# A change to a kernel

A Trainium2 kernel in raw Bass for eight cores. Each change is traced through the code before it is run; then its result is given, and at the end why.

## The inputs

From the reference program:

~~~python
kernel_name = 'mk_macaron_d1_jaxref_1024_bb3f45'
def setup_inputs(seed: int = 0):
    np.random.seed(seed)
    _w = jnp.asarray
    def _L0_attn_setup():
        import jax, jax.numpy as jnp
        import numpy as np
        B, S, E, H = (4, 4096, 1024, 16)
        D = E // H
        def _xavier(key, out_f, in_f):
            lim = float(np.sqrt(6.0 / (in_f + out_f)))
            return jax.random.uniform(key, (out_f, in_f), jnp.float32, -lim, lim)
        def _feature_map(t):
            return jax.nn.elu(t) + 1.0
        key = jax.random.key(seed)
        ks = jax.random.split(key, 9)
        x = jax.random.normal(ks[0], (B, S, E), jnp.float32)
        Wq = _xavier(ks[1], E, E)
        Wk = _xavier(ks[2], E, E)
        Wv = _xavier(ks[3], E, E)
        Wo = _xavier(ks[4], E, E)
        bq = jnp.zeros((E,), jnp.float32)
        bk = jnp.zeros((E,), jnp.float32)
        bv = jnp.zeros((E,), jnp.float32)
        bo = jnp.zeros((E,), jnp.float32)
        return {'x': x, 'Wq': Wq, 'bq': bq, 'Wk': Wk, 'bk': bk, 'Wv': Wv, 'bv': bv, 'Wo': Wo, 'bo': bo}
    _L0_attn_in = _L0_attn_setup()
    def _L0_ffn_setup():
        import jax, jax.numpy as jnp
        import numpy as np
        DIM = 1024
        MOE_HID = 512
        SHARED_HID = 2048
        N_EXPERTS = 16
        TOP_K = 2
        NORM_TOPK_PROB = True
        key = jax.random.key(seed)
        ks = jax.random.split(key, 9)
        s = 0.02
        x = jax.random.normal(ks[0], (2, 1024, DIM), dtype=jnp.float32)
        Wg = jax.random.normal(ks[1], (N_EXPERTS, DIM), dtype=jnp.float32) * s
        We_gate = jax.random.normal(ks[2], (N_EXPERTS, MOE_HID, DIM), dtype=jnp.float32) * s
        We_up = jax.random.normal(ks[3], (N_EXPERTS, MOE_HID, DIM), dtype=jnp.float32) * s
        We_down = jax.random.normal(ks[4], (N_EXPERTS, DIM, MOE_HID), dtype=jnp.float32) * s
        Ws_gate = jax.random.normal(ks[5], (SHARED_HID, DIM), dtype=jnp.float32) * s
        Ws_up = jax.random.normal(ks[6], (SHARED_HID, DIM), dtype=jnp.float32) * s
        Ws_down = jax.random.normal(ks[7], (DIM, SHARED_HID), dtype=jnp.float32) * s
        Wsg = jax.random.normal(ks[8], (1, DIM), dtype=jnp.float32) * s
        return {'x': x, 'Wg': Wg, 'We_gate': We_gate, 'We_up': We_up, 'We_down': We_down, 'Ws_gate': Ws_gate, 'Ws_up': Ws_up, 'Ws_down': Ws_down, 'Wsg': Wsg}
    _L0_ffn_in = _L0_ffn_setup()
    _d = {
        "L0_attn_x": _L0_attn_in["x"],
        "L0_attn_Wq": _L0_attn_in["Wq"],
        "L0_attn_bq": _L0_attn_in["bq"],
        "L0_attn_Wk": _L0_attn_in["Wk"],
        "L0_attn_bk": _L0_attn_in["bk"],
        "L0_attn_Wv": _L0_attn_in["Wv"],
        "L0_attn_bv": _L0_attn_in["bv"],
        "L0_attn_Wo": _L0_attn_in["Wo"],
        "L0_attn_bo": _L0_attn_in["bo"],
        "L0_ffn_Wg": _L0_ffn_in["Wg"],
        "L0_ffn_We_gate": _L0_ffn_in["We_gate"],
        "L0_ffn_We_up": _L0_ffn_in["We_up"],
        "L0_ffn_We_down": _L0_ffn_in["We_down"],
        "L0_ffn_Ws_gate": _L0_ffn_in["Ws_gate"],
        "L0_ffn_Ws_up": _L0_ffn_in["Ws_up"],
        "L0_ffn_Ws_down": _L0_ffn_in["Ws_down"],
        "L0_ffn_Wsg": _L0_ffn_in["Wsg"],
    }
    _x0 = _d["L0_attn_x"]
    _d["L0_attn_x"] = jax.random.normal(jax.random.fold_in(jax.random.key(seed), 1), (8, 2048, 1024), dtype=_x0.dtype)
    del _x0
    return _d
~~~

## The kernel

This version passes the check below. Parts that the changes do not touch are left out, as marked.

~~~python
import numpy as np
from contextlib import ExitStack
import concourse.bass as bass
import concourse.mybir as mybir
from concourse.bass_utils import run_bass_kernel_spmd
F32 = mybir.dt.float32
BF16 = mybir.dt.bfloat16
I32 = mybir.dt.int32
AF = mybir.ActivationFunctionType
ALU = mybir.AluOpType
AX = mybir.AxisListType
D = 1024
T = 2048
NTT = T // 128
NC = D // 128
NEXP = 16
HID = 512
SHID = 2048
NSTR = 3
NR = 48
PER = NR // NSTR
# ... lines 22 to 69 stand in the diff
    Wa = nc.dram_tensor("Wa", [4, 128, NC * D], F32, kind="ExternalInput")
    bq_c = nc.dram_tensor("bq_c", [128, NC], F32, kind="ExternalInput")
    b_r = nc.dram_tensor("b_r", [3, D], F32, kind="ExternalInput")
    wg_c = nc.dram_tensor("wg_c", [128, NC * 17], F32, kind="ExternalInput")
    We = [nc.dram_tensor(f"We{c}", [NEXP * 128, 4096], F32, kind="ExternalInput") for c in range(3)]
# ... lines 75 to 80 stand in the diff
        def sb(name, shape, dtype, at=None):
            n = int(np.prod(shape[1:])) * (2 if dtype == BF16 else 4)
            off = top[0] if at is None else at
            if at is None:
                top[0] = off + (n + 31) // 32 * 32
            return nc.alloc_sbuf_tensor_at(name, shape, dtype, offset=off)
        def sem(name):
            return ctx.enter_context(nc.semaphore(name))
        x_sb = sb("x_sb", [128, NTT, D], F32)
        xnT = sb("xnT", [128, NC, T], BF16)
        o_w3 = top[0]
        wst = [sb(f"wst{s}", [128, 3, 4096], BF16) for s in range(NSTR)]
        o_sl = top[0]
        slab = sb("slab", [128, 3, 2048], BF16)
        o_hts = top[0]
        hTs = sb("hTs", [128, 2, 2, 512], BF16)
        o_sg = top[0]
        sg = sb("sg", [128, 2, 512], BF16)
        o_y = top[0]
# ... lines 100 to 105 stand in the diff
        hT_r = sb("hT_r", [128, 4, 128], BF16)
        ident = sb("ident", [128, 128], BF16)
# ... lines 108 to 119 left out
        wts = sb("wts", [128, 3, NTT], F32)
# ... lines 121 to 131 left out
        den = sb("den", [128, 2, 16], F32)
        KVb = sb("KVb", [128, 8, 130], BF16)
# ... lines 134 to 142 stand in the diff
        wk = sb("wk", [128, NC, D], BF16, o_w3 + 49152)
        bk2 = sb("bk2", [2, D], BF16, o_sl)
# ... lines 145 to 166 left out
        pb = [ctx.enter_context(nc.psum_tensor(f"pb{i}", [128, 512], F32)) for i in range(8)]
        pT6 = pb[6][:, :].bitcast(BF16)
        pT7 = pb[7][:, :].bitcast(BF16)
# ... lines 170 to 173 left out
        s_w = [[sem(f"w{s}{c}_loaded") for c in range(3)] for s in range(NSTR)]
        s_sl = [sem(f"slab_loaded{c}") for c in range(3)]
# ... lines 176 to 185 stand in the diff
        p_xg = sem("rows_zeroed")
# ... lines 187 to 191 left out
        e_g = sem("gate_mm")
        e_u = sem("up_mm")
        e_h = sem("h_transposed")
        e_d = sem("down_mm")
# ... lines 196 to 222 left out
        d_h = sem("h_done")
        d_ht = sem("hT_copied")
        d_ad = sem("x_plus_shared")
        d_c0 = sem("x_plus_first")
        d_cb = sem("x_plus_second")
# ... lines 228 to 239 left out
        def lg_ap(bank, b):
            return pb[bank][:, b * 68:(b + 1) * 68]
        def lg_bank(f, b):
            return 6 if f == FFN2 and b < 2 else 7
        def sw(f, k):
            return 16 * (f * PER + k // NSTR + 1)
# ... lines 246 to 256 stand in the diff
                i = l * NTT + t
# ... lines 258 to 273 left out
            def rank(f):
# ... lines 275 to 291 left out
            def aux(f, n, j):
                for kind, a in AUX[f].get((n, j), []):
                    if kind == "ln":
                        ln_tile(LN_F1 if f == FFN1 else LN_F2, a)
                    elif kind == "lg":
                        logits(f, a)
                    elif kind == "rank":
                        rank(f)
# ... lines 300 to 307 stand in the diff
                    e.wait_ge(s_ga[slot(k)], 16 * (f * 12 + k // 4 + 1))
                    for kc in range(NC):
                        m = e.transpose(pT6[:, kc * 128:(kc + 1) * 128], xg[slot(k)][:, kc * 128:(kc + 1) * 128],
# ... lines 311 to 319 stand in the diff
                    for kc in range(4):
                        m = e.transpose(pT7[:, kc * 128:(kc + 1) * 128], h_r[:, kc * 128:(kc + 1) * 128],
# ... lines 322 to 350 stand in the diff
                                     wst[a % NSTR][:, 2, kc * 1024 + o * 512: kc * 1024 + o * 512 + 512],
                                     start=(kc == 0), stop=(kc == 3))
                    m.then_inc(e_d, 1)
# ... lines 354 to 374 stand in the diff
                            if b == 0 and hc == 0:
                                slab_in(f, a, 0)
                            e.wait_ge(a_sg, i + hc)
                            for kc in range(NC):
                                m = e.matmul(pb[0][:, :], w[:, 0, kc * 256 + hc * 128: kc * 256 + hc * 128 + 128],
                                             xcol(kc, b * 512, 512), start=(kc == 0), stop=(kc == NC - 1))
                            m.then_inc(e_g, 1)
# ... lines 382 to 387 left out
                            e.wait_ge(d_h, i + hc)
# ... lines 389 to 391 left out
                            m.then_inc(e_u, 1)
# ... lines 393 to 397 left out
                    else:
                        e.wait_ge(a_xt, f * NR + a + 1)
                        e.wait_ge(s_w[a % NSTR][0], sw(f, a))
# ... lines 401 to 405 left out
                        m.then_inc(e_g, 1)
                        h_T(f, n)
                        down_s(f, n - 1, 0, 4)
                        e.wait_ge(s_w[a % NSTR][1], sw(f, a))
                        e.wait_ge(d_h, i)
# ... lines 411 to 414 left out
                        m.then_inc(e_u, 1)
# ... lines 416 to 425 left out
            e.wait_ge(a_sg, N_G)
            e.wait_ge(d_h, N_G)
            e.wait_ge(a_y, 2 * NR)
            e.wait_ge(d_ad, 256)
            e.wait_ge(d_ht, NR)
# ... lines 431 to 540 left out
        def _(e):
# ... lines 542 to 568 left out
            def aux(f, n, j):
                for kind, a in AUX[f].get((n, j), []):
                    if kind == "ln":
                        ln_copy(LN_F1 if f == FFN1 else LN_F2, a)
            def silu(i):
                e.wait_ge(e_g, i + 1)
                if i >= 2:
# ... lines 576 to 593 stand in the diff
                        aux(f, n, 1)
# ... lines 595 to 598 left out
                        if n in LG_UNIT[f]:
                            tanh_z(f, LG_UNIT[f][n])
                        if a == 1 and b == 0:
                            tanh_d(f)
                    if f == FFN1 and kind == "S" and a == 0 and b < 2:
                        std(LN_F1, b + 2)
                        for t in range(4 * b + 8, 4 * b + 12):
                            norm(LN_F1, t)
# ... lines 607 to 614 stand in the diff
                    if f == FFN1 and kind == "S" and a == 7 and b == 3:
# ... lines 616 to 618 left out
                    if kind == "R":
                        y_copy(f, n - 1)
            for t in range(NTT):
                e.dma_start(x_sb[:, t, :], x_in[t * 128:(t + 1) * 128, :]).then_inc(s_x[t], 16)
# ... lines 623 to 635 left out
            for t in range(NTT):
                for n in range(2):
# ... lines 638 to 641 left out
                    else:
                        e.wait_ge(d_h, N_G)
                    e.activation(ek[:, n, :], pb[n][:, :], AF.Exp, bias=neg1[:, :]).then_inc(a_ek, 1)
                for n in range(2):
# ... lines 646 to 648 left out
                    e.activation(Vp[t % 2][:, 8 * n:8 * n + 8, 0:64],
                                 pb[2 + n][:, :].rearrange("p (h c) -> p h c", c=64), AF.Copy).then_inc(a_v, 1)
# ... lines 651 to 656 left out
            def q_act(i):
# ... lines 658 to 664 left out
                e.activation(eq[:, i % 2, :], pb[i % 2][:, :], AF.Exp, bias=bqs[:, qc:qc + 1]).then_inc(a_eq, 1)
                e.activation(rq[:, i % 2, :], pb[i % 2][:, :], AF.Relu, bias=bqs[:, qc:qc + 1]).then_inc(a_rq, 1)
# ... lines 667 to 689 left out
        def _(e):
            def stats(l, t):
# ... lines 692 to 694 left out
                if l == LN_AT:
                    e.wait_ge(d_cb, t + 1)
# ... lines 697 to 700 left out
                for c in range(2):
                    e.bn_stats(bst[:, t % 4, 6 * c:6 * c + 6], x_sb[:, t, c * 512:(c + 1) * 512]).then_inc(d_st, 1)
# ... lines 703 to 723 left out
            def sig(f, b):
                e.wait_ge(a_tz, f * 4 + b + 1)
                if f:
                    e.wait_ge(d_ad, 256)
                e.tensor_scalar(wts[:, 2, 4 * b:4 * b + 4], thz[:, 4 * b:4 * b + 4], 0.25, 0.25,
                                op0=ALU.mult, op1=ALU.add).then_inc(d_sig, 1)
# ... lines 730 to 750 left out
            def top_second(f):
# ... lines 752 to 763 left out
                e.tensor_tensor(M[:, :, :], oh1[:, :, :], oh2[:, :, :], op=ALU.add).then_inc(d_g, 1)
# ... lines 765 to 767 left out
            cnt, end, st = gv[:, 3, :], gv[:, 0, :], gv[:, 1, :]
# ... lines 769 to 772 left out
            def weight_rows(f):
# ... lines 774 to 779 left out
                e.tensor_scalar(cnt, cnt, BIG, None, op0=ALU.add).then_inc(d_g, 1)
                e.wait_ge(d_g, g + 15)
                e.tensor_scalar(cnt, cnt, BIG, 1.0, op0=ALU.subtract, op1=ALU.max).then_inc(d_g, 1)
# ... lines 783 to 788 left out
                e.scalar_tensor_tensor(st, cnt, -1.0, end, op0=ALU.mult, op1=ALU.add).then_inc(d_g, 1)
                e.tensor_tensor(cmp[:, :, :], bass.AP(gv, 0, [[64, 128], [0, 48], [1, 16]]),
                                bass.AP(io48, 0, [[48, 128], [1, 48], [0, 16]]), op=ALU.is_le).then_inc(d_g, 1)
# ... lines 792 to 794 left out
                e.tensor_scalar(wf, ej, 128.0, pcol[:, :], op0=ALU.mult, op1=ALU.add).then_inc(d_g, 1)
                e.tensor_tensor(m3[:, :, 1:16], e3[:, :, 1:16], e3[:, :, 0:15], op=ALU.is_equal).then_inc(d_g, 1)
                e.wait_ge(d_g, g + 23)
                e.scalar_tensor_tensor(w3[:, :, 1:16], m3[:, :, 1:16], 4096.0, w3[:, :, 1:16],
                                       op0=ALU.mult, op1=ALU.add).then_inc(d_g, 1)
                e.wait_ge(d_g, g + 24)
                if f:
                    e.wait_ge(s_w[2][2], 256)
                e.tensor_copy(wli[:, :], wf).then_inc(d_g, 1)
            def slots(f):
# ... lines 805 to 807 left out
                e.scalar_tensor_tensor(gt2[:, :, :], bass.AP(gv, 16, [[64, 128], [0, 16], [1, 16]]), 128.0, rkp,
                                       op0=ALU.mult, op1=ALU.add).then_inc(d_g, 1)
# ... lines 810 to 817 left out
            def split_slots(f):
                g = f * NGATE
                e.wait_ge(d_g, g + 30)
                e.tensor_scalar(tl, sl, 1.0 / 128, -0.49609375, op0=ALU.mult, op1=ALU.add).then_inc(d_g, 1)
                e.wait_ge(d_g, g + 31)
                e.tensor_scalar(tl, tl, BIG, None, op0=ALU.add).then_inc(d_g, 1)
# ... lines 824 to 826 left out
                e.scalar_tensor_tensor(rr, tl, -128.0, sl, op0=ALU.mult, op1=ALU.add).then_inc(d_g, 1)
                e.wait_ge(a_td, f + 1)
                if f:
                    e.wait_ge(d_cb, NTT)
                e.tensor_scalar(wts[:, 0, :], thd[:, :], 0.25, 0.25, op0=ALU.mult, op1=ALU.add).then_inc(d_g, 1)
                e.tensor_scalar(wts[:, 1, :], thd[:, :], -0.25, 0.25, op0=ALU.mult, op1=ALU.add).then_inc(d_g, 1)
            def tile_hot(f):
# ... lines 834 to 837 left out
                e.tensor_tensor(Bf[:, :, 2, :], bass.AP(io48, 0, [[48, 128], [0, 32], [1, 48]]),
                                bass.AP(gs, 32, [[96, 128], [1, 32], [0, 48]]), op=ALU.is_equal).then_inc(d_g, 1)
# ... lines 840 to 855 left out
            def indices(f):
# ... lines 857 to 860 left out
                e.tensor_copy(ixs[:, :, :].rearrange("p a j -> p (a j)"), pb[7][:, 0:144]).then_inc(d_g, 1)
# ... lines 862 to 866 left out
                e.scalar_tensor_tensor(tk, tk, -128.0, em, op0=ALU.add, op1=ALU.add).then_inc(d_g, 1)
# ... lines 868 to 872 left out
                e.scalar_tensor_tensor(em, ixs[:, 2, :], 2048.0, tk, op0=ALU.mult, op1=ALU.add).then_inc(d_g, 1)
# ... lines 874 to 917 stand in the diff
                            e.wait_ge(d_at, 8 * b + 8)
                            e.wait_ge(a_xn, 2 * NTT + 4 * b + 4)
                        else:
# ... lines 921 to 954 stand in the diff
                        add_shared(f, n - 1, 0, 4)
# ... lines 956 to 959 left out
                    if n in LG_UNIT[f] and not (f == FFN2 and LG_UNIT[f][n] == 2):
# ... lines 961 to 972 left out
                    if n in LG_UNIT[f]:
                        sig(f, LG_UNIT[f][n])
                    if f == FFN1 and a == 0 and b < 2:
                        for t in range(4 * b + 8, 4 * b + 12):
                            stats(LN_F1, t)
# ... lines 978 to 983 stand in the diff
                    stats(LN_F1, t)
                scales(LN_F1, b)
            ffn(FFN1)
            for t in range(NTT):
                for n in range(2):
# ... lines 989 to 992 left out
                    else:
                        e.wait_ge(e_d, N_D)
# ... lines 995 to 1009 left out
            def q_feat(i):
# ... lines 1011 to 1014 left out
                if blk < 2 and qc == 0:
                    e.wait_ge(d_cb, NTT)
                e.scalar_tensor_tensor(QT[blk % 2][:, qc, :], eq[:, i % 2, :], 1.0, rq[:, i % 2, :],
                                       op0=ALU.min, op1=ALU.add).then_inc(d_q, 1)
            for i in range(NC):
                q_feat(i)
            for t in range(NTT):
# ... lines 1022 to 1040 left out
                if t:
                    for n in range(2):
                        xs = x_sb[:, t - 1, n * 512:(n + 1) * 512]
                        e.wait_ge(e_wo, 2 * (t - 1) + n + 1)
                        e.tensor_tensor(xs, xs, pb[(5, 7)[n]][:, :], op=ALU.add).then_inc(d_at, 1)
# ... lines 1046 to 1048 left out
                if t in (10, 14):
                    logits_copy(FFN2, (t - 10) // 4)
                    sig(FFN2, (t - 10) // 4)
            for n in range(2):
                xs = x_sb[:, NTT - 1, n * 512:(n + 1) * 512]
                e.wait_ge(e_wo, 2 * (NTT - 1) + n + 1)
                e.tensor_tensor(xs, xs, pb[(5, 7)[n]][:, :], op=ALU.add).then_inc(d_at, 1)
# ... lines 1056 to 1063 stand in the diff
            r_x = e.to_reg(T - 1)
            r_y = e.to_reg(2 * T - 1)
            def shared(dst, sems, g, c):
                e.dma_start(dst[:, c, :], Ws[g * 128:(g + 1) * 128, c * 2048:(c + 1) * 2048]).then_inc(sems[c], 16)
            e.dma_start(wg[:, :, :].rearrange("p c g -> p (c g)"), wg_c[:, :]).then_inc(s_wg, 16)
            shared(slab, s_sl, 0, 0)
# ... lines 1070 to 1094 left out
            shared(slab, s_sl, 0, 2)
            e.wait_ge(s_x[13], 16)
            for c in range(3):
                shared(slab1, s_sl1, 1, c)
# ... lines 1099 to 1109 stand in the diff
                j = (k % NSTR) * PER + k // NSTR
                if k >= 4:
                    e.wait_ge(e_x, f * NR + k - 3)
                e.indirect_dma_start(
                    out=xg[slot(k)][:, :], out_offset=None, in_=xnd[:, :],
                    in_offset=bass.IndirectOffsetOnAxis(ap=gat[:, j:j + 1], axis=0),
                    bounds_check=r_x, oob_is_err=False).then_inc(s_ga[slot(k)], 16)
            def scatter(f, k):
                j = (k % NSTR) * PER + k // NSTR
                e.wait_ge(a_y, f * 2 * NR + 2 * k + 2)
                e.indirect_dma_start(
                    out=ypair[:, :], out_offset=bass.IndirectOffsetOnAxis(ap=sca[:, j:j + 1], axis=0),
                    in_=y[k % 3][:, :], in_offset=None,
                    bounds_check=r_y, oob_is_err=False).then_inc(s_sc[k % 3], 16)
            def paced(f, k, c):
                m = 3 * k + c - 3
# ... lines 1126 to 1147 stand in the diff
                        e.wait_ge(d_g, f * NGATE + G_IX)
                        for j in range(4):
                            e.memset(xg[j][:, :], 0.0).then_inc(p_xg, 1)
                        e.wait_ge(p_xg, 4 * (f + 1))
# ... lines 1152 to 1158 stand in the diff
                    if kind == "R":
                        if a + 4 < NR:
                            gather(f, a + 4)
                        if a + NSTR < NR:
                            e.wait_ge(e_g, i + 1)
                            paced(f, a + NSTR, 0)
                            weights(f, a + NSTR, 0)
# ... lines 1166 to 1178 stand in the diff
                e.wait_ge(e_d, N_D)
                e.memset(bk2[:, :], 1.0).then_inc(p_at, 1)
                for j in range(2):
                    e.memset(Vp[j][:, :, 64:65], 1.0).then_inc(p_at, 1)
                e.wait_ge(p_at, 3)
# ... lines 1184 to 1205 stand in the diff
        @block.sync
        def _(e):
# ... lines 1208 to 1211 left out
            def load_pair(f, t):
                if t == 0:
                    for j in range(3):
# ... lines 1215 to 1238 stand in the diff
def _stage(inputs):
# ... lines 1240 to 1250 left out
    We = []
    for k in ("gate", "up", "down"):
        w = arr(f"L0_ffn_We_{k}")
        We.append(c(np.concatenate([rows(w[i]) for i in range(NEXP)], 0)))
# ... lines 1255 to 1257 left out
    shared = {"Wa": Wa, "bq_c": bq, "b_r": b_r, "wg_c": wg, "We0": We[0], "We1": We[1], "We2": We[2], "Ws": Ws}
# ... lines 1259 to 1271 left out
~~~

## The check

Each version is built for the chip and then run in the instruction-level simulator with its race detector on. The run must end, and the outputs must be finite and agree with the reference within bounds. A version can fail by a data race, a semaphore race, a deadlock, NaN or inf, wrong values, a read of memory that it has not written, or a refusal by the build. The simulator fills memory that was never written with NaN and refuses most reads of bytes that still belong to an earlier tile.

## Change 1, to the kernel above

~~~diff
--- before.py
+++ after.py
@@ -22,48 +22,70 @@
 LN_EPS = 1e-5
 Z_EPS = 1e-6
 FFN1, FFN2 = 0, 1
+NYP = (6, 8)
 LN_F1, LN_AT, LN_F2 = 0, 1, 2
 SCRATCH = 4096
-def unit_order():
-    marks = "SSSS SSSS SS RRSRRSRRR SRSRRSRRSRRR SRSRRSRRSRRR SRRSRRRSRRRSRRRR SRRSRRRSRRRSRRRRR SSSS".replace(" ", "")
-    u = []
-    for m in marks:
-        if m == "S":
-            i = sum(v[0] == "S" for v in u)
-            u.append(("S", i // 4, i % 4))
-        else:
-            u.append(("R", sum(v[0] == "R" for v in u), 0))
-    return u
-UNITS = unit_order()
-NU = len(UNITS)
-N_G = sum(2 if u[0] == "S" else 1 for u in UNITS)
-N_D = sum(8 if u[0] == "S" else 2 for u in UNITS)
-G0, D0, S0 = [], [], []
-R_UNIT, S_UNIT = {}, {}
-CONS = []
-for _n, _u in enumerate(UNITS):
-    G0.append((G0[-1] + (2 if UNITS[_n - 1][0] == "S" else 1)) if _n else 0)
-    D0.append((D0[-1] + (8 if UNITS[_n - 1][0] == "S" else 2)) if _n else 0)
-    S0.append((S0[-1] + (1 if UNITS[_n - 1][0] == "S" else 0)) if _n else 0)
-    if _u[0] == "S":
-        S_UNIT[_u[1], _u[2]] = _n
-        CONS += [("add", S0[_n] * 8 + o + 1) for o in range(8)]
-    else:
-        R_UNIT[_u[1]] = _n
-        CONS += [("y", _u[1] * 2 + o + 1) for o in range(2)]
+class Plan:
+    def __init__(self, lead, tail):
+        self.units = []
+        for m in lead.replace(" ", ""):
+            if m == "S":
+                i = sum(u[0] == "S" for u in self.units)
+                self.units.append(("S", i // 4, i % 4))
+            else:
+                self.units.append(("R", sum(u[0] == "R" for u in self.units), 0))
+        self.units += [("S", g, b) for g, b in tail]
+        self.S = {(u[1], u[2]): n for n, u in enumerate(self.units) if u[0] == "S"}
+        self.R = {u[1]: n for n, u in enumerate(self.units) if u[0] == "R"}
+        self.first = {self.S[7, b]: self.S[6, b] for b in range(4)} if len(tail) == 8 else {}
+        self.G0, self.D0, self.A0, self.hslot, self.cons = [], [], [], [], []
+        g = d = a = i = 0
+        for n, u in enumerate(self.units):
+            self.G0.append(g)
+            self.D0.append(d)
+            self.A0.append(a)
+            self.hslot.append(i % 2)
+            g += 2 if u[0] == "S" else 1
+            i += u[0] == "S"
+            if u[0] == "R":
+                self.cons += [("y", u[1] * 2 + o + 1) for o in range(2)]
+                d += 2
+            elif n not in self.first.values():
+                self.cons += [("add", a + o + 1) for o in range(8)]
+                d += 8
+                a += 8
+        if len(tail) == 8:
+            for n, u in enumerate(self.units):
+                if u[0] == "S" and u[1] >= 6:
+                    self.hslot[n] = {(6, 0): 0, (6, 1): 1, (7, 0): 2, (7, 1): 3,
+                                     (6, 2): 0, (7, 2): 2, (6, 3): 1, (7, 3): 3}[u[1], u[2]]
+        self.n_g, self.n_d = g, d
+P = [Plan("SSSS SSSS SS RRSRRSRRR SRSRRSRRSRRR SRSRRSRRSRRR SRRSRRRSRRRSRRRR SRRSRRRSRRRSRRRRR",
+          [(7, 0), (7, 1), (7, 2), (7, 3)]),
+     Plan("SSSS SSSS SS RRS RRRS RRRS RRRS RRRS RRRS RRRS RRRS RRRS RRRS RRRS RRRS RRRRS RRRRS RRRRR",
+          [(6, 0), (6, 1), (7, 0), (7, 1), (6, 2), (7, 2), (6, 3), (7, 3)])]
+NU = len(P[0].units)
+N_G = P[0].n_g
+N_D = P[0].n_d
+COMBINE = [
+    {(P[0].S[7, 2], 2): [0], (P[0].S[7, 2], 4): [1], (P[0].S[7, 3], 2): [2], (P[0].S[7, 3], 4): [3]},
+    {(P[1].S[7, 0], 4): [0], (P[1].S[7, 1], 2): [1], (P[1].S[7, 1], 4): [2, 3], (P[1].S[6, 2], 2): [4],
+     (P[1].S[6, 2], 4): [5, 6], (P[1].S[7, 2], 4): [7, 8], (P[1].S[6, 3], 2): [9], (P[1].S[6, 3], 4): [10, 11],
+     (P[1].S[7, 3], 4): [12, 13]},
+]
 AUX = {
-    FFN1: {(S_UNIT[0, b], 0): [("lg", b)] for b in range(4)},
-    FFN2: {(S_UNIT[0, 0], 0): [("ln", 10)], (S_UNIT[0, 0], 1): [("ln", 11)], (S_UNIT[0, 0], 2): [("lg", 2)],
-           **{(S_UNIT[0, 1], j): [("ln", 12 + j)] for j in range(4)},
-           (S_UNIT[0, 2], 0): [("lg", 3)]},
+    FFN1: {(P[0].S[0, b], 0): [("lg", b)] for b in range(4)},
+    FFN2: {(P[1].S[0, 0], 0): [("ln", 10)], (P[1].S[0, 0], 1): [("ln", 11)], (P[1].S[0, 0], 2): [("lg", 2)],
+           **{(P[1].S[0, 1], j): [("ln", 12 + j)] for j in range(4)},
+           (P[1].S[0, 2], 0): [("lg", 3)]},
 }
 for _b in range(3):
     for _j in range(4):
-        AUX[FFN1].setdefault((S_UNIT[0, _b], _j), []).append(("ln", 4 * _b + 4 + _j))
+        AUX[FFN1].setdefault((P[0].S[0, _b], _j), []).append(("ln", 4 * _b + 4 + _j))
 for _f in (FFN1, FFN2):
-    AUX[_f][S_UNIT[1, 0], 3] = [("rank", 0)]
-    AUX[_f][S_UNIT[1, 3], 1] = [("idx", 0)]
-LG_UNIT = {FFN1: {S_UNIT[0, b]: b for b in range(4)}, FFN2: {S_UNIT[0, 0]: 2, S_UNIT[0, 2]: 3}}
+    AUX[_f][P[_f].S[1, 0], 3] = [("rank", 0)]
+    AUX[_f][P[_f].S[1, 3], 1] = [("idx", 0)]
+LG_UNIT = {FFN1: {P[0].S[0, b]: b for b in range(4)}, FFN2: {P[1].S[0, 0]: 2, P[1].S[0, 2]: 3}}
 def build():
     nc = bass.Bass("TRN2", target_bir_lowering=False, dynamic_dma_scratch_size=SCRATCH)
     x_in = nc.dram_tensor("x_in", [T, D], F32, kind="ExternalInput")
@@ -75,6 +97,7 @@
     Ws = nc.dram_tensor("Ws", [8 * 128, 6144], F32, kind="ExternalInput")
     out = nc.dram_tensor("out", [T, D], F32, kind="ExternalOutput")
     xnd = nc.dram_tensor("xnd", [T, D], BF16)
+    Wb = [nc.dram_tensor(f"Wb{c}", [NEXP * 128, 4096], BF16) for c in range(3)]
     ypair = nc.dram_tensor("ypair", [2 * T, D], F32)
     with ExitStack() as ctx:
         top = [(nc.sbuf_base + 31) // 32 * 32]
@@ -100,6 +123,7 @@
         y = [sb(f"y{j}", [128, D], F32) for j in range(3)]
         o_xg = top[0]
         xg = [sb(f"xg{j}", [128, D], BF16) for j in range(4)]
+        o_xt = top[0]
         xgT = sb("xgT", [128, 2, NC, 128], BF16)
         o_h = top[0]
         h_r = sb("h_r", [128, 512], BF16)
@@ -134,9 +158,11 @@
         L17 = sb("L17", [128, NTT, 17], F32)
         o_w2 = o_w3 + 2 * 24576
         slab1 = sb("slab1", [128, 3, 2048], BF16, o_w2)
+        hTx = sb("hTx", [128, 2, 2, 512], BF16, o_xt)
         xn = [sb(f"xn{j}", [128, D], BF16, o_y + 2048 * j) for j in range(4)]
         yp = [sb(f"yp{j}", [128, 2, D], F32, at) for j, at in enumerate(
-            (o_xg, o_w2 + 16384, o_w3, o_w3 + 8192, o_w3 + 16384, o_w3 + 24576))]
+            (o_xg, o_w2 + 16384, o_w3, o_w3 + 8192, o_w3 + 16384, o_w3 + 24576,
+             o_w3 + 32768, o_w3 + 40960))]
         wo = sb("wo", [128, NC, D], BF16, o_w3)
         wq = sb("wq", [128, NC, D], BF16, o_w3 + 16384)
         wv = sb("wv", [128, NC, D], BF16, o_w3 + 32768)
@@ -176,10 +202,11 @@
         s_sl1 = [sem(f"slab1_loaded{c}") for c in range(3)]
         s_ga = [sem(f"rows_gathered{j}") for j in range(4)]
         s_sc = [sem(f"y_scattered{j}") for j in range(3)]
-        s_yp = [sem(f"ypair_loaded{j}") for j in range(6)]
+        s_yp = [sem(f"ypair_loaded{j}") for j in range(8)]
         s_wa = [sem(f"attn_w_loaded{j}") for j in range(4)]
         s_bk = [sem("k_bias_loaded"), sem("v_bias_loaded")]
         s_bo = sem("o_bias_loaded")
+        s_ct = [sem(f"w_cast{c}") for c in range(3)]
         s_out = [sem(f"out_stored{j}") for j in range(2)]
         p_set = sem("pool_consts")
         p_at = sem("attn_rows_set")
@@ -246,11 +273,14 @@
         def sl_count(f, g):
             return 16 * (f * 7 + (1 if g == 0 else g))
         def yp_count(f, t):
-            return f * (3 if t % 6 < 4 else 2) + t // 6 + 1
+            return t // 6 + 1 if f == FFN1 else (0 if t % 8 > 5 else 3 if t % 8 < 4 else 2) + t // 8 + 1
         def slot(j):
             return j % 4
-        def bc(ap_t, fs, off, dims):
-            return bass.AP(ap_t, off, [[fs, 128]] + dims)
+        def slab_of(f, g):
+            return slab1 if g == 1 or (f == FFN2 and g == 7) else slab
+        def hid(f, n, hc):
+            j = P[f].hslot[n]
+            return hTs[:, j, hc, :] if j < 2 else hTx[:, j - 2, hc, :]
         @block.tensor
         def _(e):
             def ln_tile(l, t):
@@ -300,8 +330,8 @@
                     else:
                         invert(f)
             def rows_T(f, n):
-                if n + 1 < NU and UNITS[n + 1][0] == "R":
-                    k = UNITS[n + 1][1]
+                if n + 1 < NU and P[f].units[n + 1][0] == "R":
+                    k = P[f].units[n + 1][1]
                     if k == 0:
                         e.wait_ge(a_ln, (NTT if f == FFN1 else 3 * NTT))
                     e.wait_ge(a_xt, f * NR + k)
@@ -311,9 +341,9 @@
                                         ident[:, :])
                     m.then_inc(e_x, 1)
             def h_T(f, n):
-                if n and UNITS[n - 1][0] == "R":
-                    k = UNITS[n - 1][1]
-                    e.wait_ge(d_h, f * N_G + G0[n - 1] + 1)
+                if n and P[f].units[n - 1][0] == "R":
+                    k = P[f].units[n - 1][1]
+                    e.wait_ge(d_h, f * N_G + P[f].G0[n - 1] + 1)
                     e.wait_ge(d_ht, f * NR + k)
                     if k == 0:
                         e.wait_ge(d_g, f * NGATE + 44)
@@ -322,29 +352,32 @@
                                         ident[:, :])
                     m.then_inc(e_h, 1)
             def down_s(f, n, o0, o1):
-                if n < 0 or UNITS[n][0] != "S":
+                if n < 0 or P[f].units[n][0] != "S" or n in P[f].first.values():
                     return
-                w = slab1 if UNITS[n][1] == 1 else slab
-                sp = S0[n] % 2
-                e.wait_ge(d_h, f * N_G + G0[n] + 2)
-                if UNITS[n][2] == 0:
-                    slab_in(f, UNITS[n][1], 2)
+                parts = [P[f].first[n], n] if n in P[f].first else [n]
+                e.wait_ge(d_h, f * N_G + P[f].G0[n] + 2)
+                for p in parts:
+                    if P[f].units[p][2] == 0:
+                        slab_in(f, P[f].units[p][1], 2)
                 for o in range(o0, o1):
-                    q = D0[n] + o
+                    q = P[f].D0[n] + o
                     drained(f, q)
-                    for hc in range(2):
-                        m = e.matmul(pb[2 + q % 4][:, :], hTs[:, sp, hc, (o // 2) * 128:(o // 2) * 128 + 128],
-                                     w[:, 2, hc * 1024 + (o % 2) * 512: hc * 1024 + (o % 2) * 512 + 512],
-                                     start=(hc == 0), stop=(hc == 1))
+                    for i, p in enumerate(parts):
+                        w = slab_of(f, P[f].units[p][1])
+                        for hc in range(2):
+                            m = e.matmul(pb[2 + q % 4][:, :],
+                                         hid(f, p, hc)[:, (o // 2) * 128:(o // 2) * 128 + 128],
+                                         w[:, 2, hc * 1024 + (o % 2) * 512: hc * 1024 + (o % 2) * 512 + 512],
+                                         start=(i + hc == 0), stop=(p == n and hc == 1))
                     m.then_inc(e_d, 1)
             def down_r(f, n):
-                if n < 0 or UNITS[n][0] != "R":
+                if n < 0 or P[f].units[n][0] != "R":
                     return
-                a = UNITS[n][1]
+                a = P[f].units[n][1]
                 e.wait_ge(d_ht, f * NR + a + 1)
                 e.wait_ge(s_w[a % NSTR][2], sw(f, a))
                 for o in range(2):
-                    q = D0[n] + o
+                    q = P[f].D0[n] + o
                     drained(f, q)
                     for kc in range(4):
                         m = e.matmul(pb[2 + q % 4][:, :], hT_r[:, kc, :],
@@ -354,21 +387,23 @@
             def slab_in(f, g, c):
                 if g == 1:
                     e.wait_ge(s_sl1[c], 16 * (f + 1))
+                elif f == FFN2 and g == 7:
+                    e.wait_ge(s_sl1[c], 48)
                 else:
                     e.wait_ge(s_sl[c], sl_count(f, g))
             def drained(f, q):
                 if q >= 4:
-                    who, cnt = CONS[q - 4]
+                    who, cnt = P[f].cons[q - 4]
                     if who == "add":
                         e.wait_ge(d_ad, f * 256 + cnt)
                     else:
                         e.wait_ge(a_y, f * 2 * NR + cnt)
             def ffn(f):
                 l = LN_F1 if f == FFN1 else LN_F2
-                for n, (kind, a, b) in enumerate(UNITS):
-                    i = f * N_G + G0[n]
+                for n, (kind, a, b) in enumerate(P[f].units):
+                    i = f * N_G + P[f].G0[n]
                     if kind == "S":
-                        w = slab1 if a == 1 else slab
+                        w = slab_of(f, a)
                         if a == 0:
                             e.wait_ge(a_ln, l * NTT + 4 * b + 4)
                         for hc in range(2):
@@ -576,18 +611,18 @@
                     e.wait_ge(d_h, i - 1)
                 e.activation(sg[:, i % 2, :], pb[0][:, :], AF.Silu).then_inc(a_sg, 1)
             def y_copy(f, n):
-                if n >= 0 and UNITS[n][0] == "R":
-                    k = UNITS[n][1]
+                if n >= 0 and P[f].units[n][0] == "R":
+                    k = P[f].units[n][1]
                     if k >= 3:
                         e.wait_ge(s_sc[k % 3], 16 * (f * 16 + k // 3))
                     for o in range(2):
-                        q = D0[n] + o
+                        q = P[f].D0[n] + o
                         e.wait_ge(e_d, f * N_D + q + 1)
                         e.activation(y[k % 3][:, o * 512:(o + 1) * 512], pb[2 + q % 4][:, :],
                                      AF.Copy).then_inc(a_y, 1)
             def ffn(f):
-                for n, (kind, a, b) in enumerate(UNITS):
-                    i = f * N_G + G0[n]
+                for n, (kind, a, b) in enumerate(P[f].units):
+                    i = f * N_G + P[f].G0[n]
                     silu(i)
                     aux(f, n, 0)
                     if kind == "S":
@@ -607,8 +642,8 @@
                     if f == FFN2 and kind == "S" and a == 0 and b == 0:
                         for t in range(12, 16):
                             norm(LN_F2, t)
-                    if n + 1 < NU and UNITS[n + 1][0] == "R":
-                        k = UNITS[n + 1][1]
+                    if n + 1 < NU and P[f].units[n + 1][0] == "R":
+                        k = P[f].units[n + 1][1]
                         e.wait_ge(e_x, f * NR + k + 1)
                         e.activation(xgT[:, k % 2, :, :].rearrange("p c t -> p (c t)"), pT6,
                                      AF.Copy).then_inc(a_xt, 1)
@@ -874,44 +909,47 @@
                 e.wait_ge(d_g, g + 49)
                 e.tensor_copy(sca[:, :], em).then_inc(d_g, 1)
             def gate_point(f, n, p):
-                if n == S_UNIT[0, 3] and p == 4:
+                if n == P[f].S[0, 3] and p == 4:
                     top_first(f)
-                if n == S_UNIT[1, 0] and p == 1:
+                if n == P[f].S[1, 0] and p == 1:
                     top_second(f)
-                if n == S_UNIT[1, 1]:
+                if n == P[f].S[1, 1]:
                     if p == 0:
                         weight_rows(f)
                     if p == 2:
                         slots(f)
                     if p == 4:
                         split_slots(f)
-                if n == S_UNIT[1, 2]:
+                if n == P[f].S[1, 2]:
                     if p == 0:
                         tile_hot(f)
                     if p == 1:
                         tile_fields(f)
                     if p >= 2:
                         row_hot(f, p - 2)
-                if n == S_UNIT[1, 3]:
+                if n == P[f].S[1, 3]:
                     if p == 0:
                         row_hot(f, 3)
                     if p == 3:
                         indices(f)
+            added = [{}, {}]
+            mixed = [0, 0]
             def tail_point(f, n, p):
-                if n in (S_UNIT[7, 2], S_UNIT[7, 3]) and p in (2, 4):
-                    t = 2 * (n - S_UNIT[7, 2]) + p // 2 - 1
+                for t in COMBINE[f].get((n, p), []):
                     combine(f, t)
                     if f == FFN1:
                         stats(LN_AT, t)
                     if f == FFN1 and t == 3:
                         scales(LN_AT, 0)
             def add_shared(f, n, o0, o1):
-                if n < 0 or UNITS[n][0] != "S":
+                if n < 0 or P[f].units[n][0] != "S" or n in P[f].first.values():
                     return
-                kind, a, b = UNITS[n]
+                kind, a, b = P[f].units[n]
                 if o0 == 0:
                     if a:
-                        e.wait_ge(d_ad, f * 256 + 8 * S0[S_UNIT[a - 1, b]] + 8)
+                        e.wait_ge(d_ad, added[f][b])
+                        if mixed[f]:
+                            e.wait_ge(d_cb, mixed[f])
                     else:
                         e.wait_ge(d_sig, f * 4 + b + 1)
                         if f:
@@ -921,34 +959,36 @@
                             e.wait_ge(a_xn, 4 * b + 4)
                 for o in range(o0, o1):
                     t = 4 * b + o // 2
-                    q = D0[n] + o
+                    q = P[f].D0[n] + o
                     xs = x_sb[:, t, (o % 2) * 512:(o % 2) * 512 + 512]
                     e.wait_ge(e_d, f * N_D + q + 1)
                     e.scalar_tensor_tensor(xs, pb[2 + q % 4][:, :], wts[:, 2, t:t + 1], xs,
                                            op0=ALU.mult, op1=ALU.add).then_inc(d_ad, 1)
+                added[f][b] = f * 256 + P[f].A0[n] + o1
             def combine(f, t):
                 i = f * NTT + t
-                e.wait_ge(s_yp[t % 6], 32 * yp_count(f, t))
-                e.wait_ge(d_ad, f * 256 + 8 * S0[S_UNIT[7, t // 4]] + 8)
+                e.wait_ge(s_yp[t % NYP[f]], 32 * yp_count(f, t))
+                e.wait_ge(d_ad, added[f][t // 4])
                 e.wait_ge(d_g, f * NGATE + G_W)
-                e.scalar_tensor_tensor(x_sb[:, t, :], yp[t % 6][:, 0, :], wts[:, 0, t:t + 1], x_sb[:, t, :],
+                e.scalar_tensor_tensor(x_sb[:, t, :], yp[t % NYP[f]][:, 0, :], wts[:, 0, t:t + 1], x_sb[:, t, :],
                                        op0=ALU.mult, op1=ALU.add).then_inc(d_c0, 1)
                 e.wait_ge(d_c0, i + 1)
-                e.scalar_tensor_tensor(x_sb[:, t, :], yp[t % 6][:, 1, :], wts[:, 1, t:t + 1], x_sb[:, t, :],
+                e.scalar_tensor_tensor(x_sb[:, t, :], yp[t % NYP[f]][:, 1, :], wts[:, 1, t:t + 1], x_sb[:, t, :],
                                        op0=ALU.mult, op1=ALU.add).then_inc(d_cb, 1)
+                mixed[f] = i + 1
             def hT_copy(f, n):
-                if n >= 0 and UNITS[n][0] == "R":
-                    k = UNITS[n][1]
+                if n >= 0 and P[f].units[n][0] == "R":
+                    k = P[f].units[n][1]
                     e.wait_ge(e_h, f * NR + k + 1)
                     e.tensor_copy(hT_r[:, :, :].rearrange("p c t -> p (c t)"), pT7[:, 0:512]).then_inc(d_ht, 1)
             def hidden(f, n, hc):
-                i = f * N_G + G0[n]
+                i = f * N_G + P[f].G0[n]
                 e.wait_ge(a_sg, i + hc + 1)
                 e.wait_ge(e_u, i + hc + 1)
-                dst = hTs[:, S0[n] % 2, hc, :] if UNITS[n][0] == "S" else h_r[:, :]
+                dst = hid(f, n, hc) if P[f].units[n][0] == "S" else h_r[:, :]
                 e.tensor_tensor(dst, sg[:, (i + hc) % 2, :], pb[1][:, :], op=ALU.mult).then_inc(d_h, 1)
             def ffn(f):
-                for n, (kind, a, b) in enumerate(UNITS):
+                for n, (kind, a, b) in enumerate(P[f].units):
                     hT_copy(f, n - 1)
                     gate_point(f, n, 0)
                     if kind == "R":
@@ -978,6 +1018,9 @@
                         scales(LN_F1, b + 2)
                     gate_point(f, n, 4)
                     tail_point(f, n, 4)
+                if f == FFN2:
+                    combine(f, 14)
+                    combine(f, 15)
                 add_shared(f, NU - 1, 0, 8)
             for b in range(2):
                 for t in range(4 * b, 4 * b + 4):
@@ -1056,8 +1099,6 @@
             stats(LN_F2, NTT - 1)
             scales(LN_F2, 3)
             ffn(FFN2)
-            for t in range(4, 16):
-                combine(FFN2, t)
         @block.gpsimd
         def _(e):
             r_w = e.to_reg(NEXP * 128 - 1)
@@ -1099,11 +1140,17 @@
             e.wait_ge(s_sl1[0], 16)
             for c in range(3):
                 e.dma_start(wst[0][:, c, :], We[c][0:128, :]).then_inc(s_w[0][c], 16)
+            def cast(i0, i1):
+                for i in range(i0, i1):
+                    if i >= 9:
+                        e.wait_ge(s_ct[i % 3], 16 * (i // 3))
+                    e.dma_start(Wb[i % 3][i // 3 * 128:i // 3 * 128 + 128, :],
+                                We[i % 3][i // 3 * 128:i // 3 * 128 + 128, :]).then_inc(s_ct[i % 3], 16)
             def weights(f, k, c):
                 s, i = k % NSTR, k // NSTR
                 j = s * PER + i
                 e.indirect_dma_start(
-                    out=wst[s][:, c, :], out_offset=None, in_=We[c][:, :],
+                    out=wst[s][:, c, :], out_offset=None, in_=(We, Wb)[f][c][:, :],
                     in_offset=bass.IndirectOffsetOnAxis(ap=wli[:, j:j + 1], axis=0),
                     bounds_check=r_w, oob_is_err=False).then_inc(s_w[s][c], 16)
             def gather(f, k):
@@ -1126,22 +1173,27 @@
                 if m >= 0:
                     e.wait_ge(s_w[(m // 3) % NSTR][m % 3], sw(f, m // 3))
             def next_shared(f, n, c):
-                if n < 0 or UNITS[n][0] != "S" or UNITS[n][2] != 3 or UNITS[n][1] in (1, 7):
+                if n < 0 or P[f].units[n][0] != "S" or P[f].units[n][2] != 3 or P[f].units[n][1] in ((1, 7), (1, 6, 7))[f]:
                     return
-                g = UNITS[n][1]
+                g = P[f].units[n][1]
                 if c == 2:
-                    e.wait_ge(e_d, f * N_D + D0[n] + 8)
+                    e.wait_ge(e_d, f * N_D + P[f].D0[n] + 8)
                 else:
-                    e.wait_ge((e_g, e_u)[c], f * N_G + G0[n] + 2)
+                    e.wait_ge((e_g, e_u)[c], f * N_G + P[f].G0[n] + 2)
                 shared(slab, s_sl, 2 if g == 0 else g + 1, c)
             def ffn(f):
-                for n, (kind, a, b) in enumerate(UNITS):
-                    i = f * N_G + G0[n]
+                for n, (kind, a, b) in enumerate(P[f].units):
+                    i = f * N_G + P[f].G0[n]
                     next_shared(f, n, 0)
                     next_shared(f, n, 1)
                     next_shared(f, n - 1, 2)
+                    if kind == "S" and a == 1 and b == 0:
+                        cast(*((3, 6), (45, 48))[f])
                     if kind == "S" and a == 1 and b == 1:
                         e.wait_ge(d_g, f * NGATE + G_WL)
+                        if f == FFN2:
+                            for c in range(3):
+                                e.wait_ge(s_ct[c], 16 * NEXP)
                         for c in range(3):
                             weights(f, 1, c)
                     if kind == "S" and a == 1 and b == 3:
@@ -1152,7 +1204,7 @@
                         for k in range(4):
                             gather(f, k)
                     if kind == "S" and a == 2 and b == 0:
-                        e.wait_ge(e_d, f * N_D + D0[S_UNIT[1, 3]] + 8)
+                        e.wait_ge(e_d, f * N_D + P[f].D0[P[f].S[1, 3]] + 8)
                         for c in range(3):
                             paced(f, 2, c)
                             weights(f, 2, c)
@@ -1166,13 +1218,16 @@
                             e.wait_ge(e_u, i + 1)
                             paced(f, a + NSTR, 1)
                             weights(f, a + NSTR, 1)
-                    if n and UNITS[n - 1][0] == "R":
-                        k = UNITS[n - 1][1]
-                        e.wait_ge(e_d, f * N_D + D0[n - 1] + 2)
+                    if n and P[f].units[n - 1][0] == "R":
+                        k = P[f].units[n - 1][1]
+                        e.wait_ge(e_d, f * N_D + P[f].D0[n - 1] + 2)
                         if k + NSTR < NR:
                             paced(f, k + NSTR, 2)
                             weights(f, k + NSTR, 2)
                         scatter(f, k)
+                        if f == FFN2 and k == NR - 1:
+                            for c in range(3):
+                                shared(slab1, s_sl1, 7, c)
             def attn_w(dst, j):
                 e.dma_start(dst[:, :, :].rearrange("p c o -> p (c o)"), Wa[j, :, :]).then_inc(s_wa[j], 16)
             def attn_rows():
@@ -1184,22 +1239,28 @@
                 e.dma_start(bk2[0:1, :], b_r[0:1, :]).then_inc(s_bk[0], 16)
                 e.dma_start(bvr[:, :], b_r[1:2, :]).then_inc(s_bk[1], 16)
                 e.dma_start(bor[:, :], b_r[2:3, :]).then_inc(s_bo, 16)
+            cast(0, 3)
             ffn(FFN1)
             e.wait_ge(s_yp[3], 32 * yp_count(FFN1, 3))
             attn_w(wk, 0)
             attn_w(wv, 1)
             attn_rows()
+            cast(6, 16)
             e.wait_ge(d_cb, NTT)
             attn_w(wq, 2)
             attn_w(wo, 3)
+            cast(16, 28)
             e.wait_ge(e_kv, NTT)
             for c in range(3):
                 shared(slab, s_sl, 0, c)
             for c in range(3):
                 shared(slab1, s_sl1, 1, c)
+            cast(28, 42)
             e.wait_ge(e_wo, 2 * NTT)
             for c in range(3):
-                e.dma_start(wst[0][:, c, :], We[c][0:128, :]).then_inc(s_w[0][c], 16)
+                e.wait_ge(s_ct[c], 16)
+                e.dma_start(wst[0][:, c, :], Wb[c][0:128, :]).then_inc(s_w[0][c], 16)
+            cast(42, 45)
             ffn(FFN2)
             for j in range(3):
                 e.wait_ge(s_sc[j], 16 * 32)
@@ -1215,24 +1276,29 @@
                         e.wait_ge(s_sc[j], 256 * (f + 1))
                 if f == FFN1 and t == 4:
                     e.wait_ge(s_wa[1], 16)
-                if t >= 6:
-                    e.wait_ge(d_cb, f * NTT + t - 5)
+                if t >= NYP[f]:
+                    e.wait_ge(d_cb, f * NTT + t - NYP[f] + 1)
                 for k in range(2):
-                    e.dma_start(yp[t % 6][:, k, :], ypair[k * T + t * 128:k * T + (t + 1) * 128, :]
-                                ).then_inc(s_yp[t % 6], 16)
+                    e.dma_start(yp[t % NYP[f]][:, k, :], ypair[k * T + t * 128:k * T + (t + 1) * 128, :]
+                                ).then_inc(s_yp[t % NYP[f]], 16)
             for t in range(NTT):
                 store_xn(LN_F1, t)
             for t in range(NTT):
                 load_pair(FFN1, t)
             for t in range(NTT):
                 store_xn(LN_F2, t)
-            for t in range(6):
+            def store_out(b):
+                for t in range(4 * b, 4 * b + 4):
+                    e.wait_ge(d_cb, NTT + t + 1)
+                    e.wait_ge(d_ad, 256 + P[FFN2].A0[P[FFN2].S[7, b]] + 2 * (t % 4) + 2)
+                    e.dma_start(out[t * 128:(t + 1) * 128, :], x_sb[:, t, :]).then_inc(s_out[t % 2], 16)
+            for t in range(12):
                 load_pair(FFN2, t)
-            for t in range(NTT):
-                e.wait_ge(d_cb, NTT + t + 1)
-                e.dma_start(out[t * 128:(t + 1) * 128, :], x_sb[:, t, :]).then_inc(s_out[t % 2], 16)
-                if t + 6 < NTT:
-                    load_pair(FFN2, t + 6)
+            store_out(0)
+            for t in range(12, 16):
+                load_pair(FFN2, t)
+            for b in range(1, 4):
+                store_out(b)
             for j in range(2):
                 e.wait_ge(s_out[j], 16 * 8)
     return nc
~~~

### Trace

1. The diff, hunk by hunk.
   - Module level: `UNITS`, `S0`, `CONS` become two `Plan` objects; FFN2's tail is reordered and merges groups 6 and 7. `COMBINE` is new.
   - Memory: DRAM `Wb`; SBUF `hTx` at `o_xt`; `yp` grows from 6 to 8.
   - Semaphores: two more `s_yp`, three `s_ct`.
   - Helpers: `yp_count`, `slab_of`, `hid`; `bc` goes.
   - PE: `down_s` sums two units into one bank; `slab_in` waits 48 on `s_sl1`.
   - ACT: the plan index only.
   - DVE: `added`, `mixed`, `COMBINE`; the last loop of `combine` goes.
   - Pool: `cast`, gathers from `Wb` in FFN2, `slab1` reloaded with group 7.
   - SP: twelve pairs loaded ahead, then `store_out`.

2. Plan counts. FFN2's lead has 10 S, then RRS, eleven RRRS, two RRRRS and RRRRR. That is 24 S (groups 0 to 5) and 2+33+8+5 = 48 R. With 8 tail units it has 80 units, as P[0] has. Both have `n_g` = 64+48 = 112. `n_d` is 256+96 = 352 for P[0] and 224+96 = 320 for P[1]. `N_D` comes from P[0] and serves only as FFN1's total and FFN2's base, so 352 is right in both uses. Likewise `f * 256` is FFN1's full `d_ad` count.

3. Does `cons` still match the bank order? A unit in `first.values()` adds nothing to `cons`, `d` or `a`, and `down_s` and `add_shared` both return for it. (6,0), (6,1) and (7,0) share one `D0`, but only (7,0) uses it. `cons[q - 4]` therefore names the reader of the bank's previous contents.

4. Accumulation. For (7,0), `parts` is [(6,0), (7,0)]: four matmuls per `o`, start only at `i + hc == 0`, stop only at `p == n and hc == 1`. They are contiguous in one bank. `d_h >= G0[n] + 2` for (7,0) covers (6,0), whose hidden writes come earlier on DVE.

5. Hidden slots. The tail runs 60, 61, 70, 71, 62, 72, 63, 73 in slots 0, 1, 2, 3, 0, 2, 1, 3. Can (6,2) overwrite slot 0 too early? The down of (7,0) is issued in unit (7,1), before the up matmuls of (6,2). `hidden` waits `e_u` of (6,2), and the Trainium skill's TensorE page says MATMULs complete in program order. (7,2) likewise follows the down of (7,0). (6,3) and (7,3) reuse slots 1 and 3 after the down of (7,1), issued in unit (6,2). All four reuses are covered.

6. `hTx` over `xgT`: 2*2*512*2 = 4096 bytes against 2*8*128*2 = 4096, so it ends at `o_h`. The last `xgT` readers are R46 and R47. The first `hTx` write is in (7,0), after an `e_u` that follows them on PE; the ACT copy into `xgT` preceded R47 through `a_xt`. Every `hTx` slot is written before its down reads it.

7. Group 7 in `slab1`. It occupies 12288 bytes at `o_w2`, over `wst[2]`, which R47 uses (47 % 3 = 2). Pool waits `e_d >= D0[n - 1] + 2` for R47 before the loads, so PE has finished there. `yp[1]` begins at `o_w2 + 16384`, clear of it. `s_sl1` gets 16 in FFN1, 32 before FFN2, 48 here, and `slab_in` asks for 48. Slab loads: seven in FFN1, then 0, 2, 3, 4, 5, 6. `sl_count(1, 6)` = 16*13 = 208, which is thirteen loads. `next_shared` excludes 6, so group 6 survives through the last merged down.

8. Pair buffers. Slots 5 to 7 tile `wst[1]` exactly, ending at `o_w3 + 49152`. FFN1 loads slots 0 to 3 three times and 4, 5 twice; 6 and 7 never. `yp_count` adds 3, 2 or 0 accordingly. Reuse at t = 8 waits `d_cb >= 17`, which is combine 0; t = 15 waits 24, combine 7. `COMBINE` plus the two closing calls run 0 to 15 ascending, so the removed loop is fully replaced. The visible `s_sc >= 256 * (f + 1)` covers all scatters, R47's included, and through `a_y` the weight and row reads beneath these buffers.

9. Can `combine` and `add_shared` disorder one x tile? combine(0) in (7,0) waits `added[1][0]`, group 5's count. The add of (7,0) then waits `d_cb >= mixed` = 17. In (7,1), combine(1) at point 2 concerns o = 2, 3, the first half; 2 and 3 come at point 4. The calls for the second half are left out, so their exact place relative to point 4 is unseen; the `added` value recorded is the one whose adds were already emitted. combine(8) in (7,2) precedes its add in (6,3), guarded by `mixed`; 12 to 15 precede the final add, which waits `d_cb` 32. Printed lines order each pair.

10. Does SP cycle with DVE? Loads 8 to 11 need combines 0 to 3, finished by (7,1) point 4. `store_out(0)` then needs the adds of (7,0), made in unit (7,1). Load 12 needs combine 4 in (6,2), while combine 12 is only in (7,3). Load 15 needs combine 7 in (7,2). Every dependency points backwards. The stores wait both `d_cb` and `A0 + 2 * (t % 4) + 2`, exactly the add of o = 2*(t%4)+1, so whichever wrote last is covered.

11. Casts. The ranges 0-3, 3-6, 6-16, 16-28, 28-42, 42-45, 45-48 cover 48 once. For i = 9 the wait is `s_ct[0] >= 48`, the sum of 0, 3 and 6, so no partial sum releases it; i = 47 waits 240, fifteen earlier casts. The DMA page ties dtype casts to GpSimd, which issues them here. The read of `Wb[c][0:128]` waits only 16, which three early casts could share; however, the cast of i = 39 to 41 had already waited 208 on the same engine, so cast 0 is complete. Concurrent casts write other rows. Gathers for k >= 1 follow `16 * NEXP` = 256, all casts. The weights become bf16 in either path, so values stay close.

12. Left-out lines might mention `bc` or an old global; nothing printed does, and `N_G`, `N_D`, `NU` are kept. The five new semaphores are a small growth on a total that cannot be formed.

13. No fault was found. The riskiest new access is the early combine on an x tile whose shared add is still to come; `e.wait_ge(d_cb, mixed[f])`, with `e.wait_ge(d_ad, added[f][t // 4])`, closes it. The group-7 load over `wst[2]` rests on the `e_d` wait. The change is expected to pass, with residual risk in the unseen lines.

Verdict before the run: it passes the check (chance of passing: 82 in 100).

### Result

The version passed the check. It also gave the right result on a Trainium2 chip.

## Why change 1 passed

A near version deadlocked:

~~~text
DeadlockException: Deadlock detected!
simulate(): machine quiescent with 5 timeline(s) still parked — deadlock:
  Core 0: DVE waits for an instruction of its own.
  Core 0: DVE is stuck at I-16586 (EventSemaphore, just before kernel.py:973): x_plus_shared (Sem205) is 452 and must be >= 456. DVE I-16592 (TensorScalarPtr, kernel.py:966) would add 1, but comes 6 instructions after this wait, on the same engine; 27 more instructions would add to it.
[cut]
~~~

From that version to this one:

~~~diff
--- before.py
+++ after.py
@@ -958,5 +958,4 @@
                         else:
                             e.wait_ge(a_xn, 4 * b + 4)
-                    added[f][b] = f * 256 + P[f].A0[n] + 8
                 for o in range(o0, o1):
                     t = 4 * b + o // 2
@@ -966,4 +965,5 @@
                     e.scalar_tensor_tensor(xs, pb[2 + q % 4][:, :], wts[:, 2, t:t + 1], xs,
                                            op0=ALU.mult, op1=ALU.add).then_inc(d_ad, 1)
+                added[f][b] = f * 256 + P[f].A0[n] + o1
             def combine(f, t):
                 i = f * NTT + t
~~~

The fragile place is FFN2's tail, where `combine` now runs between the two halves of one unit's adds. In unit (7,1) at point 2, `combine(1)` waits `d_ad` for `added[1][0]` when only o = 0 to 3 of (7,0) have been issued.

`A0` of (7,0) is 24*8 = 192. The passing line `added[f][b] = f * 256 + P[f].A0[n] + o1`, set after the loop, gives 256 + 192 + 4 = 452. Tile 1 needs only o = 2 and 3, so 452 is enough and is always reached. A later unit's add over an already combined tile is held by `e.wait_ge(d_cb, mixed[f])`.

The near version set `A0[n] + 8` before the loop: 456. Its message shows `x_plus_shared` at 452, needing 456, with the next add six instructions later on DVE. One plus "27 more" is 28 increments still to come: 4 left of (7,0) and 8 each for (7,1), (7,2) and (7,3). The message names no call, but by the line numbers of the diff its line 973 is the first `scalar_tensor_tensor` of `combine`. `combine(0)` comes before the adds of (7,0), so `combine(1)` is the first call to ask for 456.

The rule is that a wait ahead of its own increments on one in-order queue never ends. The message shows it, and the Trainium skill's PSUM page calls VectorE's queue strict FIFO.

The trace in hindsight. Step 9 decided it: "the `added` value recorded is the one whose adds were already emitted" is exactly what the near version lacked, though the step gave it half a sentence and did not work out 452 against 456. 

Step 9 rested on left-out lines for the place of the second-half call, though it could have seen that `tail_point(f, n, 4)` closes the printed loop body, so any such call in that body comes before point 4. The near message, stopping at 452, shows that four adds of (7,0) come after the point-2 wait. The pass settles in the simulator that the point-4 combines are ordered with the second half, and that the old globals and the semaphore total raise no fault. The chip run gave the right result separately.

To carry over. When consumers are interleaved between the halves of a producer loop on the same in-order engine, check that each wait's count is no more than what that engine has already issued at that point, yet covers the piece being read.
